# A change to a kernel

A Trainium2 kernel in raw Bass. Each change is traced through the code before it is run; then its result is given, and at the end why.

## The inputs

From the reference program:

~~~python
kernel_name = 'mk_pixart_resid_d1_seqx_r4_c5c29e'
~~~

The reference program's inputs, by name, type and shape:

~~~text
x: float32 [8, 256, 512]
ctx_2048: float32 [8, 256, 512]
itok_B_779_1933: int32 [8]
L0_ffn_gate_w: float32 [512, 8]
L0_ffn_w1: float32 [8, 512, 2048]
L0_ffn_b1: float32 [8, 2048]
L0_ffn_w2: float32 [8, 2048, 512]
L0_ffn_b2: float32 [8, 512]
L0_ffn_wd: float32 [8, 512, 32]
L0_ffn_wu: float32 [8, 32, 512]
L0_ffn_sw1: float32 [512, 2048]
L0_ffn_sb1: float32 [2048]
L0_ffn_sw2: float32 [2048, 512]
L0_ffn_sb2: float32 [512]
L0_ffn_swd: float32 [512, 32]
L0_ffn_swu: float32 [32, 512]
~~~

## The kernel

This version passes the check below. Parts that the changes do not touch are left out, as marked.

~~~python
from contextlib import ExitStack
import concourse.bass as bass
from concourse import mybir
import itertools
import numpy as np
F32 = mybir.dt.float32
BF16 = mybir.dt.bfloat16
I32 = mybir.dt.int32
ALU = mybir.AluOpType
ACT = mybir.ActivationFunctionType
X_AXIS = mybir.AxisListType.X
P = 128
B, C, L = 8, 256, 512
T, D = B * C, L
HEADS, HD = 8, 32
GROUPS = T // P
GH = P // HD
QT = L // P
UNITS = GH * QT
SCALE = 1.0 / (64 ** 0.5 * float(np.log(20)))
EPS = 1e-5
E, TOPK, RANK = 8, 2, 32
F = 4 * D
CAP = int(T * 1.25 / E)
SLOTS = TOPK * CAP
CH = SLOTS // P
KB, FB = D // P, F // P
PASS = 256
FIRST = [0, *range(1, GROUPS, PASS // P), GROUPS]
PASSES = len(FIRST) - 1
DROPPED = 1 << 14
STACK = 6
WIDE = RANK * 3
RANK_TILES = P // RANK
RANK_COLS = SLOTS // RANK_TILES
NX, NS = 4, 4
NPH = 8
NST = 3
WINDOWS = GROUPS // 2
SUMMED = [2, *range(4, GROUPS)]
EARLY = 8
LATE = 8
PREP = 3
ONES = 3
PARTS = [0, 10, 14, GROUPS]
MOST = max(b - a for a, b in zip(PARTS, PARTS[1:]))
ROWS = T + SLOTS
HP = P // TOPK
def over(stream):
    return next(stream, "over") == "over"
def groups_of(p):
    return range(FIRST[p], FIRST[p + 1])
def pass_of(g):
    p = (g + 1) // 2
    return p, (g - FIRST[p]) * P
def work_order():
    plan = []
    def add(*unit):
        plan.append(unit)
    def prepare(g):
        for name, gaps in (("stats", 1), ("aggr", 1), ("rstd", 4), ("norm", 1), ("x_hi", 2), ("x_lo", 1), ("c_lo", 1), ("bounce", 1)):
            add(name, g)
            for _ in range(gaps):
                yield
    def value_step(g, t):
        for k in (1,) if g in SUMMED else range(2):
            add("values", g, t, k)
    def average(g):
        for k in range(3):
            add("den", g, k)
            yield
        add("attn", g)
        yield
        add("resid", g)
        yield
    def norm2(g):
        for name, gaps in (("stats2", 1), ("aggr2", 1), ("rstd2", 4), ("norm2", 1)):
            add(name, g)
            for _ in range(gaps):
                yield
    def rows2(g):
        for name in ("x2_hi", "x2_lo"):
            add(name, g)
            yield
# ... lines 85 to 101 left out
    def max_rows(g):
        add("rows", g)
        for h in range(GH):
            yield
            add("row", g, h)
    def scores(first, last):
        for n in range(first, last):
            g, i = divmod(n, UNITS)
            add("score", g, i % GH * QT + i // GH if g == 0 else i)
            yield
    def shared_up(p):
        add("rank", p)
        yield
        for fb in range(FB):
            add("up", p, fb)
            yield
    def shared_down(p, c):
        for fb in range(FB):
            add("down", p, c, fb)
            if fb == FB - 1:
                add("y", p, c)
            yield
    def route(part):
        for k in range(19 + PARTS[part + 1] - PARTS[part]):
            add("route", part, k)
            yield
        for _ in range((4, 12, 24)[part]):
            yield
        add("place", part)
        for k in range(10):
            add("slot", part, k)
            yield
    def scatter(part):
        for g in range(PARTS[part], PARTS[part + 1]):
            for k in range(TOPK):
                add("scatter", g, k)
                for _ in range(1 if part == len(PARTS) - 2 else 2):
                    yield
    def one_of(streams, n=1):
        for _ in range(n):
            while streams and over(streams[0]):
                streams.pop(0)
    sums = []
    def ready_sums(done):
        while sums and sums[0][0] <= done:
            add("sum", *sums.pop(0)[1])
    def exponentials_and_down(w):
        downs = [shared_down(w - 1, c) for c in range(len(groups_of(w - 1)))] if w else []
        last = w == WINDOWS - 1
        for k, g in enumerate((2 * w, 2 * w + 1)):
            score, rows = iter(()), max_rows(g + 1)
            if k == 1:
                side = [average(g - 1), norm2(g - 1), tokens(g - 1)]
                if w:
                    side.append(rows2(g - 1))
                if not last:
                    score = scores((g + 1) * UNITS, (g + 1) * UNITS + EARLY)
            else:
                side = left_over[:]
                if not last:
                    side += [prepare(g + 3)] if w else [prepare(g + 2), prepare(g + 3)]
                score = scores((g + 1) * UNITS + (UNITS - LATE if w else 0), (g + 2) * UNITS)
            for i in range(UNITS):
                if g in SUMMED and i % 2 and i > GH:
                    sums.append((g * UNITS + i, (g, i // GH, i % GH // 2)))
                add("exp", g, i)
                if i >= (UNITS - EARLY if k else 2 if w else 1):
                    next(score, None)
                    if k == 0 and w == 0 and i < 5:
                        next(score, None)
                if k == 0:
                    if i == (LATE + 2 if w else UNITS - 3):
                        add("parts", g + 1)
                    elif i > (LATE + 3 if w else UNITS - 3):
                        next(rows, None)
                if w == 0:
                    if k * UNITS + i in QUARTERS:
                        split_quarter(2 + QUARTERS.index(k * UNITS + i))
                    else:
                        low_piece()
                    if k == 0 and i == 13:
                        add("wd", E)
                    if k == 1 and i == 0:
                        add("b2_parts")
                    if k == 1 and i == UNITS - 3:
                        add("fills", 1)
                if last and k == 1 and i == 2:
                    add("first_stages")
                if i >= (ONES if k else 5 if w else 0):
                    one_of(side, 1 if k == 0 and w and i < LATE else 2)
                if not k or not last:
                    one_of(first_part)
                if last and (k or not side):
                    if early:
                        one_of(early, 4)
                    else:
                        one_of(placed)
                ready_sums(g * UNITS + i - 1)
                one_of(downs, 2 if k == 0 and i < 2 else 1)
                if i % GH == 2 and (i > GH or k == 1):
                    value_step(*divmod(g * QT + i // GH - 1, QT))
                if k == 1 and i == ONES and g - 1 in SUMMED:
                    add("ones", g - 1)
            for _ in rows if k == 0 else ():
                pass
            one_of(side, 99)
        one_of(downs, 99)
# ... lines 209 to 211 left out
        def next_scores():
            for _ in scores((a + 2) * UNITS + EARLY, (a + 3) * UNITS):
                yield
            add("parts", a + 2)
            for _ in scores((a + 3) * UNITS, (a + 4) * UNITS - LATE):
                yield
# ... lines 218 to 244 left out
                    low_piece()
                if n == 13:
                    add("wu", E)
            if n >= ONES - 1:
                one_of(chain, 1 if more and n < 9 else 2)
            if not more and n >= 9:
                one_of(placed, 2)
                if not chain:
                    one_of(routing, 6)
        one_of(chain, 99)
        for _ in ahead:
            pass
        left_over[:] = left if more else []
        if a + 5 < GROUPS:
            add("load", a + 5)
            add("c_load", a + 5)
        for _ in score:
            pass
        for _ in rows:
            pass
    def beside(*streams):
        streams = list(streams)
        while streams:
            streams = [s for s in streams if not over(s)]
            yield
    pieces, left_over = [], []
    QUARTERS = (4, 8, 13, 18, 23, 28)
    def split_quarter(n):
        add("w_split", n)
        pieces.extend((n, a) for a in range(4))
    def low_piece():
        if pieces:
            add("w_lo", *pieces.pop(0))
    for g in range(2):
        add("load", g)
        add("c_load", g)
    for g in range(2, 4):
        add("load", g)
    add("small")
    add("w_load", 0)
    first, second = prepare(0), prepare(1)
    for _ in range(8):
        next(first)
    add("k_hi", 1)
    for _ in range(2):
        next(first)
    add("store", 0)
    add("w_load", 1)
    for _ in range(10):
        next(second)
    add("store", 1)
    for _ in range(2):
        next(first, None)
# ... lines 298 to 305 left out
    add("turn_v", 1)
    add("fills", 0)
    for i, _ in enumerate(scores(0, UNITS)):
        if i == 8:
            add("scales")
        if i in (2, 9):
            split_quarter(i // 8)
        elif i > 2:
            low_piece()
# ... lines 315 to 333 left out
    def turn_slots(e):
        for c in range(CH):
            add("turn_x", e, c)
            for _ in range(6):
                yield
    def first_weights():
        add("wd", 0)
        for q in range(4):
            for _ in range(2 if q < 3 else 14):
                yield
            add("e_split", q)
            if q == 0:
                for c in range(CH):
                    add("turn_x", 0, c)
    def last_downs():
        for p in range(PASSES - 2, PASSES):
            for c in range(len(groups_of(p))):
                yield from shared_down(p, c)
# ... lines 352 to 382 left out
    add("e_y", E - 1, CH - 1)
    return plan
def blocks(e):
    return CH - 1 if e == E - 1 else CH
def build(nc, x, ctx_in, itok, gate_w, w1, b1, w2, b2, wd, wu, sw1, sb1, sw2, sb2, swd, swu, out):
    stack = ExitStack()
    with stack:
        def sb(name, shape, dt):
            return stack.enter_context(nc.sbuf_tensor(name, shape, dt))
        def sem(name):
            return stack.enter_context(nc.semaphore(name))
        mm, tr = nc.tensor.matmul, nc.tensor.transpose
        dv, ac, gp = nc.vector, nc.scalar, nc.gpsimd
        x_rows = x.rearrange("b c l -> (b c) l")
        ctx_rows = ctx_in.rearrange("b c l -> (b c) l")
        parts_dram = nc.dram_tensor("split_parts", [2, 4, P, L], BF16, kind="Internal").ap()
        xn_rows = nc.dram_tensor("normed_rows", [ROWS, 2 * D], BF16, kind="Internal").ap()
        table = nc.dram_tensor("slot_table", [E * SLOTS, 2], I32, kind="Internal").ap()
        w1h, w1l = sb("w1h", [P, KB, F], BF16), sb("w1l", [P, KB, F], BF16)
        w2h, w2l = sb("w2h", [P, FB, D], BF16), sb("w2l", [P, FB, D], BF16)
        wdf = sb("wdf", [P, KB, RANK], F32)
        wdh, wdl = sb("wdh", [P, KB, WIDE], BF16), sb("wdl", [P, KB, WIDE], BF16)
# ... lines 405 to 413 left out
        before = sb("before", [P, P], BF16)
# ... lines 415 to 428 left out
        def at(name, shape, dt, size):
            n = size
            for s in shape[1:]:
                n *= s
            t = nc.alloc_sbuf_tensor_at(name, shape, dt, offset=offset[0])
            offset[0] += n + (-n) % 64
            if offset[0] > limit:
                raise ValueError(f"{name} ends at {offset[0]}, {limit} is the limit")
            return t
# ... lines 438 to 445 left out
        QS, KS = zip(*[[at(f"{n}{i}", [P, GH, L], BF16, 2) for n in ("QS", "KS")] for i in range(NS)])
        VT = [at(f"VT{i}", [P, L], F32, 4) for i in range(2)]
        shh, shl = (hidden[:, k * FB * PASS:(k + 1) * FB * PASS].rearrange("p (f n) -> p f n", n=PASS) for k in range(2))
        last_hh, last_hl = (hidden[:, 2 * FB * PASS + k * FB * P:][:, 0:FB * P].rearrange("p (f n) -> p f n", n=P) for k in range(2))
        late_stage = at("late_stage", [P, 2048], F32, 4)
        hstage = [part[:, k * 8:k * 8 + 8, :].rearrange("p f d -> p (f d)").bitcast(F32) for part in (w2h, w2l) for k in range(2)]
        hstage += [xt_stage[:, :], *(hidden[:, k * FB * PASS:(k + 1) * FB * PASS].bitcast(F32) for k in range(2)), late_stage[:, :]]
        prob = [hidden[:, 2 * FB * PASS + 2 * i * L:][:, 0:2 * L].bitcast(F32) for i in range(NPH)]
# ... lines 454 to 457 left out
        MS = at("MS", [P, UNITS, HD], BF16, 2)
# ... lines 459 to 493 left out
        PB = stack.enter_context(nc.psum_tensor("banks", [P, 8, 512], F32))
        def bank(i):
            return PB[:, i, :]
# ... lines 497 to 502 left out
        s_bias, s_biasc = sem("s_bias"), sem("s_biasc")
        s_small = sem("s_small")
        s_x = [sem(f"s_xin{i}") for i in range(NX)]
        s_c = [sem(f"s_cin{i}") for i in range(2)]
        s_eps, s_rstd, s_eps2, s_rstd2 = (sem(n) for n in ("s_eps", "s_rstd", "s_eps2", "s_rstd2"))
        s_norm, s_xhi, s_xth = sem("s_norm"), sem("s_xhi"), sem("s_xth")
        s_xlo, s_clo, s_khi = sem("s_xlo"), sem("s_clo"), sem("s_khi")
        s_parts, s_first_parts = sem("s_parts"), [sem(f"s_first_parts{i}") for i in range(2)]
        s_stack = [sem(f"s_stack{i}") for i in range(NS)]
        s_vt, s_vtc = sem("s_vt"), sem("s_vtc")
        s_score, s_max, s_ms, s_rows, s_row = (sem(n) for n in ("s_score", "s_max", "s_ms", "s_rows", "s_row"))
        s_st, s_exp = sem("s_st"), sem("s_exp")
        s_sum, s_ones = sem("s_sum"), sem("s_ones")
        s_pv, s_den, s_attn, s_out = (sem(n) for n in ("s_pv", "s_den", "s_attn", "s_out"))
        s_x1st = [sem(f"s_x1st{i}") for i in range(NX)]
        s_x2, s_x2r = sem("s_x2"), sem("s_x2r")
        s_x2st = [sem(f"s_x2st{i}") for i in range(2)]
        s_x2t, s_x2tc, s_gate, s_logit, s_xt = (sem(n) for n in ("s_x2t", "s_x2tc", "s_gate", "s_logit", "s_xt"))
        s_rank, s_low, s_up, s_gelu, s_rgelu = (sem(n) for n in ("s_rank", "s_low", "s_up", "s_gelu", "s_rgelu"))
        s_hha, s_hl = sem("s_hha"), sem("s_hl")
        s_down, s_y = sem("s_down"), sem("s_y")
        s_yst = [sem(f"s_yst{i}") for i in range(3)]
        s_last = sem("s_last")
        s_hstage = [sem(f"s_hstage{i}") for i in range(8)]
        s_stage = [sem(f"s_stage{i}") for i in range(NST)]
        s_whi, s_wlo, s_wlog = sem("s_whi"), sem("s_wlo"), sem("s_wlog")
        s_wd, s_wdc, s_wu, s_wuc, s_rankb = (sem(n) for n in ("s_wd", "s_wdc", "s_wu", "s_wuc", "s_rankb"))
        s_iota, s_fill, s_zero, s_spare = sem("s_iota"), sem("s_fill"), sem("s_zero"), sem("s_spare")
        s_rsub, s_rexp, s_counted, s_place, s_chosen, s_entry = (
            sem(n) for n in ("s_rsub", "s_rexp", "s_counted", "s_place", "s_chosen", "s_entry"))
        s_counts = sem("s_counts")
        s_scatter, s_table, s_others = sem("s_scatter"), sem("s_table"), sem("s_others")
        s_gather = [sem(f"s_gather{c}") for c in range(CH)]
        s_turned = sem("s_turned")
        s_ytc, s_yt = sem("s_ytc"), sem("s_yt")
        CONSTANTS, FILLS = 9, NS + 3
        plan = work_order()
        nth, kinds = {}, {}
        for unit in plan:
            kinds[unit[0]] = kinds.get(unit[0], 0) + 1
            nth[unit] = kinds[unit[0]]
        score_bank, score_before, in_bank, taken = {}, {}, {}, [0, 0]
        for unit in plan:
            if unit[0] in ("score", "exp"):
                _, g, i = unit
                w = g // 2
                first = w == 0 or (unit[0] == "score" and g == 2 and i < EARLY)
                if unit[0] == "score" and i < EARLY and g % 2 == 0 and g > 2:
                    score_bank[unit] = 4 + i % 2
                    if i >= 2:
                        score_before[unit] = ("score", g, i - 2)
                elif unit[0] == "score" and i >= UNITS - LATE and g % 2 and g > 1:
                    score_bank[unit] = 2 + i % 2
                    if i >= UNITS - LATE + 2:
                        score_before[unit] = ("score", g, i - 2)
                else:
                    ring = (0, 6, 1, 7) if first else (0, 1)
                    b = ring[taken[first] % len(ring)]
                    taken[first] += 1
                    score_bank[unit] = b
                    score_before[unit] = in_bank.get(b)
                    in_bank[b] = unit
        shared_bank_of, shared_before, shared_unit, turn_bank, had, ring_turn = {}, {}, [], {}, {}, 0
        for unit in plan:
            if unit == ("place", 0):
                first_place = len(shared_unit)
            if (unit[0] in ("rank", "up") or (unit[0] == "down" and unit[3] == 0)
                    or (unit[0] == "turn" and unit[1] and unit[1] % 2 == 0)):
                wider = unit[0] == "up" and unit[1] >= PASSES - 2 and (unit[1] == PASSES - 1 or unit[2] >= 2)
                ring = (6, 7, 0, 1) if wider else (6, 7)
                b = ring[ring_turn % len(ring)]
                ring_turn += 1
                shared_bank_of[unit[:3]], shared_before[unit[:3]] = b, had.get(b)
                had[b] = unit[:3]
                shared_unit.append(unit[:3])
            if unit[0] == "turn":
                turn_bank[unit[1]] = shared_bank_of.get(unit, 5)
        def place_bank(part):
            return (shared_bank_of[shared_unit[first_place]], 2, 5)[part]
        def sum_no(g, t, j):
            return 6 * SUMMED.index(g) + 2 * max(t - 1, 0) + j + 1
        def up_no(p, fb):
            return p * FB + fb + 1
        def e_up_no(e, fb):
            return PASSES * FB + e * FB + fb + 1
        def down_no(p):
            return FIRST[p + 1]
        def e_down_no(e, d):
            return GROUPS + e * KB + d + 1
        def e_y_no(e, c):
            return GROUPS + e * CH + c + 1
        def yst_before(n, r):
            return 16 * ((n - r + 2) // 3)
        def low_no(e):
            return PASSES + e + 1
        def split_no(j):
            return 8 + j + 1
        def sync_program(sp):
            dma = nc.sync.dma_start
            def load_quarter(n):
                e, q = divmod(n, 8)
                src = (w1[e].rearrange("(k p) f -> p k f", p=P)[:, :, q * 512:q * 512 + 512] if q < 4
                       else w2[e].rearrange("(k p) d -> p k d", p=P)[:, (q - 4) * 4:(q - 4) * 4 + 4, :])
                dma(stage[n % NST][:, :].rearrange("p (a w) -> p a w", w=512), src).then_inc(s_stage[n % NST], 16)
            for unit in plan:
                kind = unit[0]
                if kind == "load":
                    g = unit[1]
                    rows = slice(P * g, P * g + P)
                    if g >= NX:
                        sp.wait_ge(s_x2, g - NX + 1)
                        sp.wait_ge(s_x1st[g % NX], 16 * (g // NX))
                    dma(xin[g % NX][:, :], x_rows[rows, :]).then_inc(s_x[g % NX], 16)
                elif kind == "c_load":
                    g = unit[1]
                    rows = slice(P * g, P * g + P)
                    if g >= 2:
                        sp.wait_ge(s_clo, g - 1)
                        sp.wait_ge(s_khi, g - 1)
                        sp.wait_ge(s_vt, g - 1)
                    dma(cin[g % 2][:, :], ctx_rows[rows, :]).then_inc(s_c[g % 2], 16)
                elif kind == "small":
                    dma(scale_i[:, :], itok.rearrange("(a b) -> a b", a=1).partition_broadcast(P).rearrange("p a b -> p (a b)")).then_inc(s_small, 16)
# ... lines 626 to 636 left out
                elif kind == "bounce" and unit[1] < 2:
                    g = unit[1]
                    sp.wait_ge(s_first_parts[g], 16)
                    for dst, parts in ((QS[g], (0, 1, 0)), (KS[g], (2, 2, 3))):
                        for k, which in enumerate(parts):
                            dma(dst[HD * k:HD * k + HD, :, :],
                                parts_dram[g, which].rearrange("(h p) c -> p h c", p=HD)).then_inc(s_stack[g], 16)
                elif kind == "bounce":
# ... lines 645 to 654 left out
                    sp.wait_ge(s_parts, 16 * (g - 1))
                    for dst, parts in ((QS[s], (0, 1, 0)), (KS[s], (2, 2, 3))):
                        for k, which in enumerate(parts):
                            dma(dst[HD * k:HD * k + HD, :, :],
                                parts_dram[g % 2, which].rearrange("(h p) c -> p h c", p=HD)).then_inc(s_stack[s], 16)
                elif kind == "w_load":
                    n = unit[1]
                    w, q = (sw1, n) if n < 4 else (sw2, n - 4)
                    src = (w.rearrange("(k p) f -> p k f", p=P)[:, :, q * 512:q * 512 + 512] if n < 4
                           else w.rearrange("(k p) d -> p k d", p=P)[:, q * 4:q * 4 + 4, :])
                    dma(hstage[n].rearrange("p (a w) -> p a w", w=512), src).then_inc(s_hstage[n], 16)
                elif kind == "rank_load":
                    dma(wdf[:, :, :], swd.rearrange("(k p) r -> p k r", p=P)).then_inc(s_wd, 16)
# ... lines 668 to 724 left out
                elif kind == "e_split":
                    j = unit[1]
                    n = j + NST - 1
                    if j and n < 8 * E:
                        sp.wait_ge(s_whi, split_no(n - NST))
                        sp.wait_ge(s_wlo, n - NST + 1)
                        load_quarter(n)
# ... lines 732 to 742 left out
        def pool_program(pool):
            gp.memset(ident[:, :], 0.0).then_inc(s_pool, 1)
            pool.wait_ge(s_pool, 1)
            gp.affine_select(out=ident[:, :], in_=ident[:, :], compare_op=ALU.not_equal, fill=1.0,
                             base=0, pattern=[[-1, P]], channel_multiplier=1).then_inc(s_pool, 1)
            pool.wait_ge(s_pool, 2)
            gp.tensor_copy(identb[:, :], ident[:, :]).then_inc(s_pool, 1)
            gp.memset(before[:, :], 0.0).then_inc(s_pool, 1)
            pool.wait_ge(s_pool, 4)
            gp.affine_select(out=before[:, :], in_=before[:, :], compare_op=ALU.is_ge, fill=1.0,
                             base=0, pattern=[[-1, P]], channel_multiplier=1).then_inc(s_pool, 1)
            gp.memset(ones[:, :], 1.0).then_inc(s_pool, 1)
            gp.memset(ones_f[:, :], 1.0).then_inc(s_pool, 1)
            gp.memset(half[:, :], -0.5).then_inc(s_pool, 1)
            gp.memset(MS[:, :, :], 0.0).then_inc(s_pool, 1)
            pool.wait_ge(s_pool, CONSTANTS)
            stores = 0
            for unit in plan:
                kind = unit[0]
                if kind == "rstd":
                    g = unit[1]
                    pool.wait_ge(s_eps, g + 1)
                    gp.tensor_tensor(mv[:, 0, 3:4], mv[:, 0, 2:3], half[:, :], ALU.pow).then_inc(s_rstd, 1)
                elif kind == "rstd2":
                    g = unit[1]
                    pool.wait_ge(s_eps2, g + 1)
                    gp.tensor_tensor(mv[:, 1, 3:4], mv[:, 1, 2:3], half[:, :], ALU.pow).then_inc(s_rstd2, 1)
                elif kind == "fills":
                    if unit[1] == 0:
                        pool.wait_ge(s_clo, 2)
                    else:
                        pool.wait_ge(s_wlog, 28)
                    for i in range(2 * unit[1], 2 * unit[1] + 2):
                        gp.memset(KS[i][96:P, :, :], 1.0).then_inc(s_fills, 1)
                        pool.wait_ge(s_fills, i + 1)
                    if unit[1] == 0:
                        continue
                    gp.memset(wus[96:P, :], 0.0).then_inc(s_fills, 1)
                    pool.wait_ge(s_fills, NS + 1)
                    for i in range(2):
                        gp.memset(low[i][96:P, :], 1.0).then_inc(s_fills, 1)
                        pool.wait_ge(s_fills, NS + 2 + i)
                elif kind == "w_lo":
                    _, n, a = unit
                    q = n % 4
                    dst_hi, dst_lo = (w1h, w1l) if n < 4 else (w2h, w2l)
                    cols = (slice(None), slice(q * 512, q * 512 + 512)) if n < 4 else (slice(q * 4, q * 4 + 4), slice(None))
                    pool.wait_ge(s_whi, n + 1)
                    if n >= 4:
                        pool.wait_ge(s_wlog, 12 if n < 6 else 16)
                    whole, hi, lo = (hstage[n].rearrange("p (a w) -> p a w", w=512), dst_hi[:, cols[0], cols[1]],
                                     dst_lo[:, cols[0], cols[1]])
                    gp.tensor_tensor(lo[:, a], whole[:, a], hi[:, a], ALU.subtract).then_inc(s_wlog, 1)
                elif kind == "y":
                    _, p, c = unit
                    g = FIRST[p] + c
                    pool.wait_ge(s_y, g + 1)
                    pool.wait_ge(s_x1st[g % NX], 16 * (g // NX + 1))
                    gp.dma_start(out[P * g:P * g + P, :], yout[g % 3][:, :], accum_op=ALU.add).then_inc(s_yst[g % 3], 16)
                    stores += 1
                elif kind == "start_routing":
                    gp.iota(rank_of_e[:, :], pattern=[[-1, E]], base=E, channel_multiplier=0,
                            allow_small_or_imprecise_dtypes=True).then_inc(s_iota, 1)
                    gp.iota(first_slot[:, :], pattern=[[SLOTS, E]], base=0, channel_multiplier=0,
                            allow_small_or_imprecise_dtypes=True).then_inc(s_iota, 1)
                    gp.memset(empty[:, :, 1], 0).then_inc(s_iota, 1)
                    gp.iota(empty[:, :, 0].rearrange("p (e c) -> p e c", c=CH), pattern=[[0, E], [P, CH]], base=T,
                            channel_multiplier=1).then_inc(s_iota, 1)
                    for k in range(TOPK):
                        gp.iota(entry[:, :, k, 0], pattern=[[P, GROUPS]], base=0, channel_multiplier=1).then_inc(s_iota, 1)
                elif kind == "spare_rows":
                    pool.wait_ge(s_khi, GROUPS - 1)
                    pool.wait_ge(s_clo, GROUPS - 1)
                    pool.wait_ge(s_vtc, GROUPS - 1)
                    gp.memset(zrows, 0.0).then_inc(s_zero, 1)
                elif kind == "scatter":
                    _, g, k = unit
                    if k == 0 and g in PARTS:
                        pool.wait_ge(s_iota, 6)
                        pool.wait_ge(s_fill, 16)
                        pool.wait_ge(s_entry, PARTS.index(g) + 1)
                    gp.indirect_dma_start(out=table, out_offset=bass.IndirectOffsetOnAxis(ap=slot_of[:, g, k:k + 1], axis=0),
                                          in_=entry[:, g, k, :], in_offset=None, bounds_check=E * SLOTS - 1,
                                          oob_is_err=False).then_inc(s_scatter, 16)
                elif kind == "gather":
# ... lines 828 to 841 left out
                    for c in range(CH):
                        gp.indirect_dma_start(out=xg[:, c, :], out_offset=None, in_=xn_rows,
                                              in_offset=bass.IndirectOffsetOnAxis(ap=slots[:, e, c, 0:1], axis=0),
                                              bounds_check=ROWS - 1, oob_is_err=True).then_inc(s_gather[c], 16)
                elif kind == "e_y":
# ... lines 847 to 852 left out
                    rows, landed = (yout[n % 3], s_yst[n % 3]) if e < E - 1 else (last_rows[c], s_last)
                    gp.indirect_dma_start(out=out, out_offset=bass.IndirectOffsetOnAxis(ap=slots[:, e, c, 0:1], axis=0),
                                          in_=rows[:, :], in_offset=None, bounds_check=ROWS - 1, oob_is_err=True,
                                          compute_op=ALU.add).then_inc(landed, 16)
        def act_program(act):
            act.wait_ge(s_pool, CONSTANTS)
            for unit in plan:
                kind = unit[0]
                if kind == "x_hi" and unit[1] != 1 or kind == "k_hi":
# ... lines 862 to 868 left out
                    if g >= 2:
                        act.wait_ge(s_norm, g - 1)
                        ac.activation(split[g % 2][:, 0, :], xn[:, :], ACT.Copy).then_inc(s_xhi, 1)
                elif kind == "fills" and unit[1] == 0:
                    act.wait_ge(s_scale, 1)
                    ac.activation(scales[:, :], scale_f[:, :], ACT.Ln).then_inc(s_act, 1)
# ... lines 875 to 894 left out
                    if n >= NPH:
                        act.wait_ge(s_pv, (n - NPH) // GH + 1)
                    was_g, was_i = divmod(n - NPH, UNITS)
                    if was_g in SUMMED:
                        act.wait_ge(s_sum, sum_no(was_g, was_i // GH, was_i % GH // 2))
                    ac.activation(prob[n % NPH], bank(score_bank[unit]), ACT.Exp,
                                  scale=scales[:, g // 2:g // 2 + 1]).then_inc(s_exp, 1)
                elif kind == "turn":
                    g = unit[1]
                    act.wait_ge(s_x2t, g + 1)
                    if g:
                        act.wait_ge(s_xt, g)
                        act.wait_ge(s_gate, g)
                    ac.activation(x2t[:, :, :].rearrange("p k t -> p (k t)"), bank(turn_bank[g]), ACT.Copy).then_inc(s_x2tc, 1)
                elif kind == "gate":
                    g = unit[1]
                    p, col = pass_of(g)
                    act.wait_ge(s_x2tc, g + 1)
                    if g == 0:
                        act.wait_ge(s_wlog, 20)
                    if p >= 2:
                        act.wait_ge(s_up, up_no(p - 2, FB - 1))
                    ac.activation(xth[p % 2][:, :, col:col + P], x2t[:, :, :], ACT.Copy).then_inc(s_xth, 1)
                elif kind == "w_split":
                    n = unit[1]
                    q = n % 4
                    dst = w1h[:, :, q * 512:q * 512 + 512] if n < 4 else w2h[:, q * 4:q * 4 + 4, :]
                    act.wait_ge(s_hstage[n], 16)
                    if n in (4, 6):
                        act.wait_ge(s_wlog, 4 if n == 4 else 8)
                    ac.activation(dst, hstage[n].rearrange("p (a w) -> p a w", w=512), ACT.Copy).then_inc(s_whi, 1)
                elif kind == "rank":
                    p = unit[1]
                    act.wait_ge(s_rank, p + 1)
                    if p:
                        act.wait_ge(s_low, p)
                    b = shared_bank_of["rank", p]
                    w = P * len(groups_of(p))
                    ac.activation(lowf[:, 0:w], bank(b)[0:WIDE, 0:w], ACT.Gelu).then_inc(s_rgelu, 1)
                elif kind == "up":
                    _, p, fb = unit
                    n = p * FB + fb
                    act.wait_ge(s_up, n + 1)
                    if p == 0 and fb == 0:
                        act.wait_ge(s_wlog, 28)
                    if n >= 4:
                        act.wait_ge(s_hl, n - 3)
                    b = shared_bank_of["up", p, fb]
                    w = P * len(groups_of(p))
                    h_out = hf[n % 2][:, n % 4 // 2 * PASS:][:, 0:w]
                    ac.activation(h_out, bank(b)[:, 0:w], ACT.Gelu, bias=sb1cols[:, fb:fb + 1]).then_inc(s_gelu, 1)
                    if p < PASSES - 1:
                        act.wait_ge(s_gelu, n + 1)
                        if p and fb == 0:
                            act.wait_ge(s_down, down_no(p - 1))
                        ac.activation(shh[:, fb, 0:w], h_out, ACT.Copy).then_inc(s_hha, 1)
# ... lines 951 to 963 left out
                elif kind == "e_split":
# ... lines 965 to 967 left out
                    if q < 4:
                        if q == 0:
                            act.wait_ge(s_up, up_no(PASSES - 1, FB - 1) if e == 0 else e_up_no(e - 1, FB - 1))
                        dst = w1h[:, :, q * 512:q * 512 + 512]
                    else:
                        if q == 4:
                            act.wait_ge(s_down, down_no(PASSES - 1) if e == 0 else e_down_no(e - 1, KB - 1))
                        dst = w2h[:, (q - 4) * 4:(q - 4) * 4 + 4, :]
                    ac.activation(dst, stage[j % NST][:, :].rearrange("p (a w) -> p a w", w=512), ACT.Copy).then_inc(s_whi, 1)
                elif kind == "e_rank":
                    e = unit[1]
# ... lines 979 to 1013 left out
        def half_of(ap, j=None):
            if j is None:
                return ap[:, 0:CAP].rearrange("p (c r) -> p c r", r=HP)
            return ap.rearrange("p (c r) -> p c r", r=P)[:, :, j * HP:j * HP + HP]
        def by_half(ap):
            return ap.rearrange("p (c j r) -> p j c r", j=TOPK, r=HP)
        def pair_no(kind, e, k):
            return e * (1 + FB + KB) + {"e_rank": 0, "e_up": 1, "e_down": 1 + FB}[kind] + k
        def pair(kind, e, k):
            return pair_no(kind, e, k) % 2 * 2
        def dve_program(dve):
            dve.wait_ge(s_pool, CONSTANTS)
            chain = 0
            def link(issued):
                nonlocal chain
                issued.then_inc(s_dve, 1)
                chain += 1
            for unit in plan:
                kind = unit[0]
                if kind in ("stats", "stats2"):
# ... lines 1034 to 1070 left out
                elif kind == "c_lo":
# ... lines 1072 to 1074 left out
                    dv.tensor_tensor(split[g % 2][:, 3, :], cin[g % 2][:, :], split[g % 2][:, 2, :], ALU.subtract).then_inc(s_clo, 1)
                elif kind == "fills" and unit[1] == 0:
                    dve.wait_ge(s_small, 96)
                    dv.tensor_copy(scale_f[:, :], scale_i[:, :]).then_inc(s_scale, 1)
# ... lines 1079 to 1096 left out
                elif kind == "parts":
# ... lines 1098 to 1104 left out
                    dv.scalar_tensor_tensor(MS[:, :, 1], mx, -1.0, MS[:, :, 0], ALU.mult, ALU.subtract).then_inc(s_ms, 1)
                elif kind == "sum":
                    _, g, t, j = unit
                    pairs = slice(2 * j * L, 2 * j * L + 2 * L)
                    dve.wait_ge(s_exp, g * UNITS + t * GH + 2 * j + 2)
                    if t == 1 and j == 0:
                        if g == SUMMED[0]:
                            dve.wait_ge(s_wlog, 32)
                        else:
                            dve.wait_ge(s_ones, SUMMED.index(g))
                    if t > 1:
                        dve.wait_ge(s_sum, sum_no(g, t, j) - 2)
                    dv.tensor_tensor(prob_sum[:, pairs], prob_pairs[j] if t == 1 else prob_sum[:, pairs],
                                     prob_pairs[t % 2 * 2 + j], ALU.add).then_inc(s_sum, 1)
                elif kind == "den":
                    _, g, k = unit
                    by_block = rden[:, :].rearrange("p (b r) -> p b r", r=HD)
                    if k == 0:
                        dve.wait_ge(s_pv, QT * (g + 1))
                        if g in SUMMED:
                            dve.wait_ge(s_ones, SUMMED.index(g) + 1)
                        if g:
                            dve.wait_ge(s_out, g)
# ... lines 1128 to 1212 left out
                elif kind == "up":
# ... lines 1214 to 1217 left out
                    if p < PASSES - 1:
                        if n == 0:
                            dve.wait_ge(s_wlog, 28)
                        dve.wait_ge(s_hha, n + 1)
                        dv.tensor_tensor(shl[:, fb, 0:w], h_out, shh[:, fb, 0:w], ALU.subtract).then_inc(s_hl, 1)
# ... lines 1223 to 1239 left out
                elif kind == "e_split":
                    j = unit[1]
                    q = j % 8
                    dve.wait_ge(s_whi, split_no(j))
                    lo, hi = ((w1l[:, :, q * 512:q * 512 + 512], w1h[:, :, q * 512:q * 512 + 512]) if q < 4
                              else (w2l[:, (q - 4) * 4:(q - 4) * 4 + 4, :], w2h[:, (q - 4) * 4:(q - 4) * 4 + 4, :]))
                    dv.tensor_tensor(lo, stage[j % NST][:, :].rearrange("p (a w) -> p a w", w=512), hi, ALU.subtract).then_inc(s_wlo, 1)
                elif kind in ("route", "slot"):
# ... lines 1248 to 1251 left out
                    def wide(ap):
                        return ap[:, gs].unsqueeze(2).to_broadcast([P, n, E])
                    def over_groups(ap):
                        return ap.unsqueeze(1).to_broadcast([P, n, E])
# ... lines 1256 to 1336 left out
        def pe_program(pe):
# ... lines 1338 to 1340 left out
            def slot_cols(e, j):
                return nc.tensor.shape_register(4 * (e % 2) + j)
            def bank_cols(e, j):
                return nc.tensor.shape_register(4 * (e % 2) + 2 + j)
# ... lines 1345 to 1362 left out
            def wait_for_pair(kind, e, k):
                n = pair_no(kind, e, k) - 2
                if n < 0:
                    return
                e, k = divmod(n, 1 + FB + KB)
                if k == 0:
                    pe.wait_ge(s_rgelu, PASSES + e + 1)
                elif k <= FB:
                    pe.wait_ge(s_gelu, e_up_no(e, k - 1))
                else:
                    pe.wait_ge(s_ytc, e * KB + k - FB)
            for unit in plan:
                kind = unit[0]
                if kind == "fills" and unit[1] == 0:
                    pe.wait_ge(s_small, 96)
                    tr(bank(5)[:, 0:P], b1rows[:, :], ident[:, :])
# ... lines 1379 to 1508 left out
                            n += 1
                            issued = mm(bank(b)[0:WIDE, 0:w], weights[:, kb, :], data[:, kb, 0:w], start=n == 1, stop=n == 3 * KB)
                    issued.then_inc(s_rank, 1)
                elif kind == "up":
                    _, p, fb = unit
                    if p == 0 and fb == 0:
                        pe.wait_ge(s_whi, 4)
                        pe.wait_ge(s_wlog, 16)
                    b = shared_bank(unit)
                    f0 = fb * P
                    w = P * len(groups_of(p))
                    n = 0
                    for weights, data in ((w1h, xth[p % 2]), (w1h, xtl[p % 2]), (w1l, xth[p % 2])):
                        for kb in range(KB):
                            n += 1
                            issued = mm(bank(b)[:, 0:w], weights[:, kb, f0:f0 + P], data[:, kb, 0:w], start=n == 1, stop=n == 3 * KB)
                    issued.then_inc(s_up, 1)
                elif kind == "down":
                    _, p, c, fb = unit
                    cols = slice(c * P, c * P + P)
                    if fb == 0:
                        b_down = shared_bank(unit[:3])
                        pe.wait_ge(s_low, p + 1)
                        if p == 0 and c == 0:
                            pe.wait_ge(s_wuc, 1)
                            pe.wait_ge(s_rankb, 48)
                            pe.wait_ge(s_whi, 8)
                            pe.wait_ge(s_wlog, 32)
                        mm(bank(b_down), low[p % 2][:, cols], wus[:, :], start=True, stop=False)
                    if c == 0:
                        pe.wait_ge(s_hl, up_no(p, fb))
                    hi, lo = (shh, shl) if p < PASSES - 1 else (last_hh, last_hl)
                    for k, (a, w) in enumerate(((hi, w2h), (hi, w2l), (lo, w2h))):
                        issued = mm(bank(b_down), a[:, fb, cols], w[:, fb, :], start=False, stop=(fb, k) == (FB - 1, 2))
                    if fb == FB - 1:
                        issued.then_inc(s_down, 1)
                elif kind == "place":
                    part = unit[1]
                    first, last = PARTS[part:part + 2]
                    n_all = (last - first) * TOPK * E
                    b = place_bank(part)
                    pe.wait_ge(s_counted, part + 1)
                    if part == 0:
                        shared_bank(unit)
                    else:
                        pe.wait_ge(s_max, UNITS * GROUPS)
                    if part == 2:
                        pe.wait_ge(s_logit, GROUPS)
                        totals = bank(5)[:, P:P + TOPK * E]
                        mm(totals, ones[:, :], earlier[:, GROUPS - 1, :], start=True, stop=False)
                        mm(totals, ones[:, :], onehotb[:, GROUPS - 1, :], start=False, stop=True)
                    mm(bank(b)[:, 0:n_all], before[:, :], onehotb[:, first:last, :].rearrange("p g k -> p (g k)"), start=True, stop=False)
                    mm(bank(b)[:, 0:n_all], ones[:, :], earlier[:, first:last, :].rearrange("p g k -> p (g k)"),
# ... lines 1562 to 1570 left out
                elif kind in ("e_rank", "e_up"):
# ... lines 1572 to 1594 left out
                    else:
                        if fb % 4 == 0:
                            pe.wait_ge(s_whi, split_no(8 * e + fb // 4))
                            pe.wait_ge(s_wlo, 8 * e + fb // 4 + 1)
                        f0 = fb * P
                        for weights, data in ((w1h, hi), (w1h, lo), (w1l, hi)):
                            for kb in range(KB):
                                k += 1
# ... lines 1603 to 1608 left out
                elif kind == "e_down":
# ... lines 1610 to 1625 left out
                    if d == 0:
                        pe.wait_ge(s_hl, e_up_no(e, fb))
                        if fb % 4 == 0:
                            pe.wait_ge(s_whi, split_no(8 * e + 4 + fb // 4))
                            pe.wait_ge(s_wlo, 8 * e + 4 + fb // 4 + 1)
                    for k, (w, a) in enumerate(((w2h, hh), (w2l, hh), (w2h, hl))):
                        for j in range(TOPK):
                            issued = mm(half_of(bank(b0 + j)).shape_from_register(bank_cols(e, j)), w[:, fb, rows],
# ... lines 1634 to 1637 left out
                elif kind == "e_last":
                    fb = unit[1]
                    cols = slice((CH - 1) * P, CH * P)
                    if fb == 0:
                        mm(bank(6), low[(PASSES + E - 1) % 2][:, cols], wus[:, :], start=True, stop=False)
                    for k, (a, w) in enumerate(((hh, w2h), (hh, w2l), (hl, w2h))):
                        issued = mm(bank(6), a[:, fb, cols], w[:, fb, :], start=False, stop=(fb, k) == (FB - 1, 2))
                    if fb == FB - 1:
# ... lines 1646 to 1658 left out
        def _(engine):
            sync_program(engine)
        @block.gpsimd
        def _(engine):
            pool_program(engine)
        @block.scalar
        def _(engine):
            act_program(engine)
        @block.vector
        def _(engine):
            dve_program(engine)
        @block.tensor
        def _(engine):
            pe_program(engine)
_INPUTS = ["x", "ctx_2048", "itok_B_779_1933", "L0_ffn_gate_w", "L0_ffn_w1", "L0_ffn_b1", "L0_ffn_w2", "L0_ffn_b2",
           "L0_ffn_wd", "L0_ffn_wu", "L0_ffn_sw1", "L0_ffn_sb1", "L0_ffn_sw2", "L0_ffn_sb2", "L0_ffn_swd", "L0_ffn_swu"]
def kernel(**inputs):
# ... lines 1676 to 1679 left out
    for name in _INPUTS:
        a = np.ascontiguousarray(inputs[name])
        arrays[f"in_{name}"] = a
        args.append(nc.dram_tensor(f"in_{name}", a.shape, mybir.dt.from_np(a.dtype), kind="ExternalInput").ap())
    out = nc.dram_tensor("out_rows", (ROWS, D), F32, kind="ExternalOutput").ap()
# ... lines 1685 to 1688 left out
~~~

## The check

Each version is built for the chip and then run in the instruction-level simulator with its race detector on. The run must end, and the outputs must be finite and agree with the reference within bounds. A version can fail by a data race, a semaphore race, a deadlock, NaN or inf, wrong values, a read of memory that it has not written, or a refusal by the build. The simulator fills memory that was never written with NaN and refuses most reads of bytes that still belong to an earlier tile. The race detector takes semaphore waits and drains, with what follows from them, as order. Queue order serves between TensorE's matmuls and transposes, except in the row-tile case below; on another engine it does not order a compute instruction's write after an earlier compute instruction's read, whatever the distance. It also counts as data races, when nothing orders them, two engines on one PSUM bank and 32-partition quadrant, reads included; two matmuls from different row tiles of one tiling mode into one bank and quadrant; and two Pool instructions in which different Q7 cores both read or both write the same 16 partitions, the cores being counted from each operand's start partition. A wait on an engine's compute instruction covers its earlier compute instructions. Most reads of SBUF or PSUM bytes last written under another tensor's name are refused, padding included.

## Change 1, to the kernel above

~~~diff
--- before.py
+++ after.py
@@ -175,10 +175,15 @@
                     elif i > (LATE + 3 if w else UNITS - 3):
                         next(rows, None)
                 if w == 0:
-                    if k * UNITS + i in QUARTERS:
-                        split_quarter(2 + QUARTERS.index(k * UNITS + i))
+                    n = k * UNITS + i
+                    if n in QUARTERS:
+                        split_quarter(2 + QUARTERS.index(n))
                     else:
                         low_piece()
+                    if n in CASTS:
+                        add("w_cast", 4 + CASTS.index(n))
+                    if n in CAST_LOWS:
+                        pieces.extend((4 + CAST_LOWS.index(n), a) for a in range(4))
                     if k == 0 and i == 13:
                         add("wd", E)
                     if k == 1 and i == 0:
@@ -268,7 +273,7 @@
             streams = [s for s in streams if not over(s)]
             yield
     pieces, left_over = [], []
-    QUARTERS = (4, 8, 13, 18, 23, 28)
+    QUARTERS, CASTS, CAST_LOWS = (4, 8), (12, 13, 16, 17), (18, 21, 24, 27)
     def split_quarter(n):
         add("w_split", n)
         pieces.extend((n, a) for a in range(4))
@@ -526,6 +531,7 @@
         s_hstage = [sem(f"s_hstage{i}") for i in range(8)]
         s_stage = [sem(f"s_stage{i}") for i in range(NST)]
         s_whi, s_wlo, s_wlog = sem("s_whi"), sem("s_wlo"), sem("s_wlog")
+        s_cast = [sem(f"s_cast{i}") for i in range(4)]
         s_wd, s_wdc, s_wu, s_wuc, s_rankb = (sem(n) for n in ("s_wd", "s_wdc", "s_wu", "s_wuc", "s_rankb"))
         s_iota, s_fill, s_zero, s_spare = sem("s_iota"), sem("s_fill"), sem("s_zero"), sem("s_spare")
         s_rsub, s_rexp, s_counted, s_place, s_chosen, s_entry = (
@@ -577,6 +583,7 @@
                 shared_unit.append(unit[:3])
             if unit[0] == "turn":
                 turn_bank[unit[1]] = shared_bank_of.get(unit, 5)
+        lows_by_fills = sum(unit[0] == "w_lo" for unit in plan[:plan.index(("fills", 1))])
         def place_bank(part):
             return (shared_bank_of[shared_unit[first_place]], 2, 5)[part]
         def sum_no(g, t, j):
@@ -596,7 +603,7 @@
         def low_no(e):
             return PASSES + e + 1
         def split_no(j):
-            return 8 + j + 1
+            return 4 + j + 1
         def sync_program(sp):
             dma = nc.sync.dma_start
             def load_quarter(n):
@@ -771,7 +778,7 @@
                     if unit[1] == 0:
                         pool.wait_ge(s_clo, 2)
                     else:
-                        pool.wait_ge(s_wlog, 28)
+                        pool.wait_ge(s_wlog, lows_by_fills)
                     for i in range(2 * unit[1], 2 * unit[1] + 2):
                         gp.memset(KS[i][96:P, :, :], 1.0).then_inc(s_fills, 1)
                         pool.wait_ge(s_fills, i + 1)
@@ -782,13 +789,21 @@
                     for i in range(2):
                         gp.memset(low[i][96:P, :], 1.0).then_inc(s_fills, 1)
                         pool.wait_ge(s_fills, NS + 2 + i)
+                elif kind == "w_cast":
+                    n = unit[1]
+                    pool.wait_ge(s_wlog, 4 if n < 6 else 8)
+                    gp.dma_start(w2h[:, (n - 4) * 4:(n - 4) * 4 + 4, :],
+                                 sw2.rearrange("(k p) d -> p k d", p=P)[:, (n - 4) * 4:(n - 4) * 4 + 4, :]).then_inc(s_cast[n - 4], 16)
                 elif kind == "w_lo":
                     _, n, a = unit
                     q = n % 4
                     dst_hi, dst_lo = (w1h, w1l) if n < 4 else (w2h, w2l)
                     cols = (slice(None), slice(q * 512, q * 512 + 512)) if n < 4 else (slice(q * 4, q * 4 + 4), slice(None))
-                    pool.wait_ge(s_whi, n + 1)
-                    if n >= 4:
+                    if n < 4:
+                        pool.wait_ge(s_whi, n + 1)
+                    else:
+                        pool.wait_ge(s_cast[n - 4], 16)
+                        pool.wait_ge(s_hstage[n], 16)
                         pool.wait_ge(s_wlog, 12 if n < 6 else 16)
                     whole, hi, lo = (hstage[n].rearrange("p (a w) -> p a w", w=512), dst_hi[:, cols[0], cols[1]],
                                      dst_lo[:, cols[0], cols[1]])
@@ -918,10 +933,8 @@
                 elif kind == "w_split":
                     n = unit[1]
                     q = n % 4
-                    dst = w1h[:, :, q * 512:q * 512 + 512] if n < 4 else w2h[:, q * 4:q * 4 + 4, :]
+                    dst = w1h[:, :, q * 512:q * 512 + 512]
                     act.wait_ge(s_hstage[n], 16)
-                    if n in (4, 6):
-                        act.wait_ge(s_wlog, 4 if n == 4 else 8)
                     ac.activation(dst, hstage[n].rearrange("p (a w) -> p a w", w=512), ACT.Copy).then_inc(s_whi, 1)
                 elif kind == "rank":
                     p = unit[1]
@@ -1532,7 +1545,6 @@
                         if p == 0 and c == 0:
                             pe.wait_ge(s_wuc, 1)
                             pe.wait_ge(s_rankb, 48)
-                            pe.wait_ge(s_whi, 8)
                             pe.wait_ge(s_wlog, 32)
                         mm(bank(b_down), low[p % 2][:, cols], wus[:, :], start=True, stop=False)
                     if c == 0:
~~~

### Trace

**1. Diff, hunk by hunk.**
- Window 0 of `exponentials_and_down`: `n = k*UNITS+i`; adds `w_cast` units 4..7 at positions in `CASTS`, and pushes the low pieces of 4..7 at `CAST_LOWS`.
- `QUARTERS` shrinks to (4, 8); `CASTS` = (12,13,16,17), `CAST_LOWS` = (18,21,24,27).
- Four semaphores `s_cast`.
- `lows_by_fills` counts the `w_lo` units before `("fills", 1)`.
- `split_no` becomes 4+j+1.
- Pool `fills` 1 waits on `lows_by_fills` instead of 28.
- Pool `w_cast`: DMA from `sw2` (fp32, DRAM) into four blocks of `w2h` (bf16), +16 on `s_cast[n-4]`.
- Pool `w_lo`, n≥4: waits on `s_cast` and `s_hstage` instead of `s_whi`.
- ACT `w_split` only writes `w1h`; its `s_wlog` wait goes.
- PE `down` loses `s_whi` 8.

**2. Piece schedule.** `scores(0, UNITS)` splits quarter 0 at i=2 and quarter 1 at i=9. Lows of 0 go at 3..6, lows of 1 at 10..13, so 8 are done before window 0. In window 0, n=4 splits 2 and n=8 splits 3. Lows of 2 fall at 5, 6, 7, 9; lows of 3 at 10, 11, 12, 13. Total 16 after n=13. The push at 18 comes after that trip's `low_piece()`, so lows of 4 fall at 19..22, lows of 5 at 23..26, lows of 6 at 27..30. Quarter 7 has its first at 31, and three pieces remain. The old schedule left two. The later `low_piece()` call stands in a partly left-out loop that already served leftovers; its exact condition is not visible. The printed lines show nothing that limits it to two.

**3. Does the new fills wait cover enough?** The old count at n=29 is 7 quarters of 4 = 28, so the constant was exactly the number of lows before the memsets. The new count is 16 + 11 (19..29) = 27, and the list expression computes 27. Keeping 28 would have stuck Pool, since the 28th low is issued at n=30, after fills. Why the wait exists: `KS[i][96:P]` starts at partition 96, so its Q7 cores, counted from that start, differ from the cores that write 96..127 in a `w_lo` starting at 0. The order is needed against every earlier Pool write that starts at partition 0 and covers 96..127. At n=29 the low is added directly before `fills`, because neither cast list contains 29 and the side streams run later in the trip. Waiting for 27 therefore covers the last Pool compute instruction before the memsets and its compute predecessors. The lows at 30 and 31 come after `pool.wait_ge(s_fills, NS + 2 + i)`, which orders the memsets before them. Closed.

**4. Is the `w2h` write by DMA ordered after the staged use of those bytes?** `hstage[0]` is `w2h[:, 0:8]` and `hstage[1]` is `w2h[:, 8:16]`. Casts 4 and 5 write blocks 0..7, casts 6 and 7 blocks 8..15. `pool.wait_ge(s_wlog, 4 if n < 6 else 8)` holds issue until the lows of 0 (or 0 and 1) completed. Those lows followed `pool.wait_ge(s_whi, n + 1)`, so ACT's read of the same stage is finished, and ACT had waited for `s_hstage[n]`, so the load has landed. Both read and write hazards close. The counts 4 and 8 are issued on Pool well before position 12, so no self-block arises.

**5. Is the cast legal?** The Trainium skill's DMA page ties casting during a DMA to GpSimd, which issues it here. Both sides are [128, 4, 512] with a contiguous last dim, in SBUF and DRAM, with no PSUM. Rounding of the DMA may differ from ACT's, but `lo` is computed as `whole - hi` from the actual `w2h` bytes, so any such difference is absorbed in `w2l`.

**6. `w_lo` reads for n≥4.** It reads `w2h` blocks and the stage. `s_cast[n-4]` ≥ 16 is the full increment of the only DMA on that semaphore, so all engines have landed. `s_hstage[n]` ≥ 16 covers the fp32 stage, previously obtained through ACT. It writes `w2l` blocks over `hstage[2]` (n 4, 5) or `hstage[3]` (6, 7): the waits 12 and 16 mean lows of 2 or 3 are done, and those had waited on `s_whi` 3 or 4, covering ACT's reads. Each overwritten byte keeps its tensor name, since `hstage[0]` to `hstage[3]` are bitcasts of `w2h`/`w2l`. One in-flight DMA per `s_cast` means no shared counting. Closed.

**7. Consumers of the other stages.** `gate` g=0 on ACT waits `s_wlog` 20; the 20th low is now at n=22. `average(0)` takes five steps, `norm2` seven, from n=19 at two per trip, so `tokens(0)` begins near n=25, after it. ACT and DVE `up` wait for 28 before `shh`/`shl` overwrite stages 5 and 6: 28 means lows of 4, 5 and 6 are done. ACT no longer reads those stages, so nothing else must be covered. `sum` for g=2 waits 32 before using its buffer. The lows of 4..7 themselves wait only on DMAs and earlier lows, so these waits can likely be met provided the three leftovers are issued where the two were.

**8. `s_whi` numbering.** ACT raises it 4 times from `w_split`, then once per `e_split` j: value 5+j, which is `split_no(j)`. SP's `split_no(n - NST)`, DVE's and PE's waits all use the function. PE `up` waits for 4, the four `w1h` quarters. The 8 in `down` would now be met only by expert splits, and it was removed. No other printed constant exceeds 4.

**9. PE `down` without `s_whi`.** It reads `w2h` blocks 0..15. `pe.wait_ge(s_wlog, 32)` stays; the 32 lows include all of quarters 4..7, each behind its `s_cast` wait, so the DMA writes precede the matmuls transitively. Later ACT `e_split` q=4 overwrites `w2h` behind `s_down`, which follows the same chain.

**10. Names and resources.** `sw2` is an argument of `build`, visible in `pool_program`. `CASTS` is assigned before the windows run. Four more semaphores likely stay within the kernel's budget. No SBUF is added. Whether unseen SP lines react to `w_split` 4..7 cannot be told; the printed `w_load` branch does not depend on it.

**11. Weighing.** No printed line leads to a fault. The riskiest new access is the cast DMA into `w2h` over staged `w1` data, closed by `s_wlog` 4/8; the next is PE's read of `w2h`, closed by `s_wlog` 32. The residual doubt is the left-out place that drains three pieces. The forecast is that the version passes.

Verdict before the run: it passes the check (chance of passing: 86 in 100).

### Result

The version passed the check.

## Why change 1 passed

A near version failed with a data race:

~~~text
RaceCondition: Single-core race (core 0)
READ(xt_stage_49) without proper synchronization with prior op WRITE(xt_stage_49) that updates s_hstage4 to 16, but this READ only waited on s_hstage4 >= 0. The prior op is SDMA packets on HWDGE queue of SP (qSPDynamicHW) engines 0,1,2,3,4,5,6,7,8,9,10,11,12,13,14,15 (#36 on engine 0).
Prior Instruction I-161 :  SP DMACopy out=[dt.float32@xt_stage_49_set:[[2048, 128], [512, 4], [1, 512]]] in=[dt.float32@in_L0_ffn_sw2_set:[[512, 128], [65536, 4], [1, 512]]] queue=qSPDynamicHW mode=Copy oob_is_err=True cce_op=AluOpType.bypass single_packet=False ant_dge_precooked=True  update:S[s_hstage4]+=16
[cut]
~~~

From that version to this one:

~~~diff
--- before.py
+++ after.py
@@ -274,5 +274,5 @@
             yield
     pieces, left_over = [], []
-    QUARTERS, CASTS, CAST_LOWS = (4, 8), (14, 15, 18, 20), (16, 19, 22, 25)
+    QUARTERS, CASTS, CAST_LOWS = (4, 8), (12, 13, 16, 17), (18, 21, 24, 27)
     def split_quarter(n):
         add("w_split", n)
@@ -584,4 +584,5 @@
             if unit[0] == "turn":
                 turn_bank[unit[1]] = shared_bank_of.get(unit, 5)
+        lows_by_fills = sum(unit[0] == "w_lo" for unit in plan[:plan.index(("fills", 1))])
         def place_bank(part):
             return (shared_bank_of[shared_unit[first_place]], 2, 5)[part]
@@ -778,5 +779,5 @@
                         pool.wait_ge(s_clo, 2)
                     else:
-                        pool.wait_ge(s_wlog, 28)
+                        pool.wait_ge(s_wlog, lows_by_fills)
                     for i in range(2 * unit[1], 2 * unit[1] + 2):
                         gp.memset(KS[i][96:P, :, :], 1.0).then_inc(s_fills, 1)
@@ -803,4 +804,5 @@
                     else:
                         pool.wait_ge(s_cast[n - 4], 16)
+                        pool.wait_ge(s_hstage[n], 16)
                         pool.wait_ge(s_wlog, 12 if n < 6 else 16)
                     whole, hi, lo = (hstage[n].rearrange("p (a w) -> p a w", w=512), dst_hi[:, cols[0], cols[1]],
@@ -1544,5 +1546,4 @@
                             pe.wait_ge(s_wuc, 1)
                             pe.wait_ge(s_rankb, 48)
-                            pe.wait_ge(s_whi, 8)
                             pe.wait_ge(s_wlog, 32)
                         mm(bank(b_down), low[p % 2][:, cols], wus[:, :], start=True, stop=False)
~~~

Before the change, Pool's low pieces for n≥4 got the landing of the fp32 stage second-hand. ACT's `w_split` ran `act.wait_ge(s_hstage[n], 16)` and raised `s_whi`, and Pool waited with `pool.wait_ge(s_whi, n + 1)`. The change removes both for quarters 4 to 7. `s_cast[n - 4]` shows only that the cast DMA filled `w2h`, yet `gp.tensor_tensor(lo[:, a], whole[:, a], hi[:, a], ALU.subtract)` also reads `whole`, the stage loaded by another DMA on SP. The added `pool.wait_ge(s_hstage[n], 16)` orders that load.

The near version lacks this line. Its message names the missing order: a READ of `xt_stage_49`, which is `hstage[4]`, waited only on `s_hstage4 >= 0` against SP's load I-161 from `sw2`. The text is cut before the reader, so the Pool subtraction for n = 4 is the likely one. The deciding rule comes from the message and from the Trainium skill's DMA page: a DMA's full semaphore count shows that its data landed, and the completion of another engine's DMA, issued without a wait for the first, does not show it.

The other new access, the cast over the staged `w1` data in `w2h`, is held by `pool.wait_ge(s_wlog, 4 if n < 6 else 8)`.

On a chip. No chip run of this version is shown, and a pass in the simulator leaves that open.

The trace in hindsight. The forecast was right. Step 6 decided it: it noted that the stage's landing was "previously obtained through ACT" and closed it with the direct `s_hstage[n]` wait, the exact line whose absence raced in the near version. Step 11 ranked other accesses as riskiest.

Recounted: 16 lows by n=13, 27 by n=29, the 20th at n=22, three pieces left over, and `split_no(j)` = 5+j.

Steps 2 and 7 rested on left-out lines for draining the three leftover pieces, and step 10 on unseen SP lines; the pass settles both for this check.

To carry over. When an engine stops relaying a DMA's completion because its work moves to another path, list every buffer that the remaining reader takes and check that a wait, direct or relayed, still covers each; here the new DMA's semaphore does not cover the stage that SP's DMA loads.
